# A change to a kernel

A Trainium2 kernel in raw Bass. Each change is traced through the code before it is run; then its result is given, and at the end why.

## The kernel

This version passes the check below. Parts that the changes do not touch are left out, as marked.

~~~python
import concourse.bass as bass
from concourse import mybir
from contextlib import ExitStack
def graph_and_experts(nc, x, src, dst, edge, gnn_w, gnn_b, diff_w, wr, br, wgate, bgate,
                      w1, w3, w2, coef, paths, ctrl, f1, f2, out):
    F32, BF16, I32 = mybir.dt.float32, mybir.dt.bfloat16, mybir.dt.int32
    ALU, ACT, AX = mybir.AluOpType, mybir.ActivationFunctionType, mybir.AxisListType
    P = 128
    N, D = x.shape
    H = N // P
    KC = D // P
    E = src.shape[0]
    T = E // P
    NP = coef.shape[0]
    U = 32
    NS = D // U
    G = wr.shape[1]
    EX = wgate.shape[1]
    HC = w2.shape[0] // P
    STEPS = diff_w.shape[0] - 1
    TG = 16
    NG = N // TG
    ES = ctrl.shape[1]
    FC = f2.shape[0] // P
    EQ = ES // FC
    FE = P // EQ
    PH = P // TG
    ROWQ = 4
    RQ = P // ROWQ
    EQX = EX // ROWQ
    QF = FC // EQ
    GR = 32 // TG
    NR = P // 32
    BLOCKS = [10, 14, 10]
    FIRST = [0, 10, 24]
    KEPT = [8, 6, 4]
    PT = 4
    PE_TILES = 8
    PT2 = [k - PT for k in KEPT]
    ROW_PATHS = -(-NP // 3)
    COL_PATHS = -(-NP // 6)
    assert NS ** 6 <= 2 ** 24
    LEAD, REST_LEAD = 6, 11
    NB = len(BLOCKS)
    QT = -(-PE_TILES // 4)
    BMAX = max(BLOCKS)
    LATE = FIRST[2]
    SLOTS = 12
    OWN_SLOTS, XN_SLOTS, PART_SLOTS = 5, 2, 3
    DR = 5
    BEHIND = 14
    DIRECT = [0, 8, 0]
    FREE_SLOTS = 2
    SPLIT = 8
    KEPT_AT = BLOCKS[2] - KEPT[2] - (BLOCKS[2] - SPLIT)
    SPLIT_ROWS = 2
    OH_A, OH_B = 7, 9
    STEP_W = N + 2
    assert sum(BLOCKS) == T and STEPS == 3
    with ExitStack() as ctx:
        def sb(name, shape, dt=F32):
            return ctx.enter_context(nc.sbuf_tensor(name, shape, dt))
        def sem(name):
            return ctx.enter_context(nc.semaphore(name))
        psum = ctx.enter_context(nc.psum_tensor("psum", [P, 8 * 512], F32))
        bank = [psum[:, i * 512:(i + 1) * 512] for i in range(8)]
        def product_sums(room, n, k):
            b = room.bitcast(mybir.dt.uint8).rearrange("p (s e) -> p s e", e=4 * n)
            return b[:, bass.ds(k, 1), :].rearrange("p o e -> p (o e)").bitcast(F32)
        def path_sums(k):
            return product_sums(psum[:, 4 * 512:], PT * U, k)
        def more_sums(b, k):
            return product_sums(psum[:, 0:NS * PT2[b] * U], PT2[b] * U, k)
# ... lines 74 to 96 left out
        xn_rows = nc.dram_tensor("xn_rows", [N, D], F32, kind="Internal").ap()
        big = sb("big", [P, (2 * BLOCKS[0] + BLOCKS[1] + BLOCKS[1] - KEPT[1]) * D + T * STEP_W // 2 + 2 * T + 3 * NP])
        prod = sb("prod", [P, OWN_SLOTS, BMAX, U])
        dst_oh = sb("dst_oh", [P, DR, N])
        xparts = sb("xparts", [P, 3, H, D], BF16)
        ident = sb("ident", [P, P])
        iota_w = sb("iota_w", [P, STEP_W], BF16)
        iota_b = iota_w[:, 0:N]
        node_id = sb("node_id", [P, H])
        zero_b = sb("zero_b", [P, P], BF16)
        tie = sb("tie", [P, P])
        take = carve(sb("row_room", [P, EQ + P // EQ + 2 * PH + GR + 2 * P])[:])
# ... lines 109 to 121 left out
        def extra_slots(room, n):
            return room[:, 0:n * BMAX * U].rearrange("p (s t u) -> p s t u", s=n, u=U)
# ... lines 124 to 129 left out
        def slot(n):
            return slots[n % SLOTS]
        def direct(b, p):
            return p < DIRECT[b]
# ... lines 134 to 140 left out
        x1g = [take([BLOCKS[0], D]), take([BLOCKS[1], D])]
        late_sums = take([BLOCKS[1] - KEPT[1], D])
        sum_room = [take([BLOCKS[0], D]), late_sums]
        step_room = take([T * STEP_W], BF16)
        steps = step_room.rearrange("p (t n) -> p t n", n=STEP_W)
        dst_ohb = step_room[:, 0:T * N].rearrange("p (t n) -> p t n", n=N)
        idx_i = take([2, T], I32)
        path_i = take([NP, 3], I32)[0:1]
        kept_sums = [sum_room[0][:, 0:KEPT[0], :], x1g[1][:, 0:KEPT[1], :], sum_room[0][:, 0:KEPT[2], :]]
        rest_sums = [sum_room[0][:, KEPT[0]:, :], sum_room[1], sum_room[0][:, KEPT[2]:, :]]
        take = carve(x1g[1].rearrange("p t f -> p (t f)"))
        sum_parts = take([SPLIT, 3, D], BF16)
# ... lines 153 to 201 left out
        def load_words(engine, lo, n):
            regs = [engine.alloc_register(f"{engine.engine.name}_word{load_words.made + i}") for i in range(n)]
            load_words.made += n
            engine.load(regs, path_w[0:1, lo:lo + n])
            return [engine.snap(r, donate=True, min_val=0, max_val=NS ** 6 - 1) for r in regs]
        load_words.made = 0
        def moved(engine, value, top):
            reg = engine.alloc_register(f"{engine.engine.name}_moved{load_words.made}")
            load_words.made += 1
            engine.reg_mov(reg, value)
            return engine.snap(reg, donate=True, min_val=0, max_val=top)
        def move_word(engine, words, i):
            words[i] = moved(engine, words[i], NS ** 6 - 1)
        def column(word, field):
            v = word
            if field:
                v = v // NS ** field
            if field < 5:
                v = v % NS
            return nc.s_assert_within(v, 0, NS - 1,
                                      skip_runtime_bounds_check_because="segment numbers are below the segments")
        def segment(ap, seg):
            b = ap.bitcast(mybir.dt.uint8).rearrange("p t (s u) -> p t s u", u=4 * U)
            return b[:, :, bass.ds(seg, 1), :].rearrange("p t o u -> p t (o u)").bitcast(mybir.dt.float32)
        def first_column(words, p):
            return column(words[p % ROW_PATHS], 2 * (p // ROW_PATHS))
        def out_column(words, p):
            return column(words[p % ROW_PATHS], 2 * (p // ROW_PATHS) + 1)
        def single_column(words, p):
            return column(words[p // 6], p % 6)
        def scatter_order(b):
            tiles = [FIRST[b] + i % BLOCKS[b] for i in range(KEPT[b], KEPT[b] + BLOCKS[b])]
            return [(FIRST[b] + i, t) for i, t in enumerate(tiles)]
        def tile_sums(b, t):
            i = t - FIRST[b]
            return kept_sums[b][:, i, :] if i < KEPT[b] else rest_sums[b][:, i - KEPT[b], :]
        def scatter_paths(b):
            n = BLOCKS[b - 1] if b else 0
            return [1 + i * (NP - 4) // n for i in range(n)]
        scatter_tile = {n: t for b in range(NB) for n, t in scatter_order(b)}
        split_tiles = [t for _, t in scatter_order(NB - 1)][BLOCKS[NB - 1] - SPLIT:]
        def gather_bank(t):
            return bank[(0, 1, 2, 4, 5, 6, 7, 3)[t % 8]]
        def sum_banks(b):
            return [4, 5, 6, 7] + list(range(PT2[b]))
        def banks_before(b):
            return sum(len(sum_banks(i)) for i in range(b))
        def rows_bank(q, h):
            return bank[(6, 7, 0, 1, 2, 3, 4, 5)[H * q + h]]
        def y_rows(i):
            k, r = divmod(i, NR)
            return yT[:, 2 * k:2 * k + 2].rearrange("p k c (h r n) -> p h (k c) r n", h=H, r=NR)[:, :, :, r, :]
        def f2_sb(c):
            return f2_lo[:, c, :] if c < 6 else f2_hi[:, c - 6, :]
        x_in, idx_in, w_in, w1_in, w3_in, w2_in = (sem(n) for n in
                                                   ("x_in", "idx_in", "w_in", "w1_in", "w3_in", "w2_in"))
        edge_in = [sem(f"edge_in{b}") for b in range(NB)]
        ctrl_in, f1_in, f2_in, f2b_in, small_in, stored = (sem(n) for n in ("ctrl_in", "f1_in", "f2_in", "f2b_in", "small_in", "stored"))
        bias_in, path_in, packed = sem("bias_in"), sem("path_in"), sem("packed")
        made = sem("made")
        const = sem("const")
        chain = sem("chain")
        var_ready, root_ready = sem("var_ready"), sem("root_ready")
        xn_ready, xn_act, centred = sem("xn_ready"), sem("xn_act"), sem("centred")
        xnT_ps, xnT_a, xnT_v = sem("xnT_ps"), sem("xnT_a"), sem("xnT_v")
        idx_ready, onehot = sem("idx_ready"), sem("onehot")
        steps_v, steps_a, dst_hot = sem("steps_v"), sem("steps_a"), sem("dst_hot")
        shift_v, shift_a = sem("shift_v"), sem("shift_a")
        h_ps, h_ready = sem("h_ps"), sem("h_ready")
        bc_ps, bc_copied, src_made = sem("bc_ps"), sem("bc_copied"), sem("src_made")
        cnt_ps, link_ready, sym_ps, adj_ready = (sem(n) for n in ("cnt_ps", "link_ready", "sym_ps", "adj_ready"))
        cmat_ready, s2_ps, s3_ps, series_ready, series2_ready = (
            sem(n) for n in ("cmat_ready", "s2_ps", "s3_ps", "series_ready", "series2_ready"))
        diff_ps, relu_done = sem("diff_ps"), sem("relu_done")
        logit_ps, route_in, exp_done, tw_ready, twT_ps, twT_ready = (
            sem(n) for n in ("logit_ps", "route_in", "exp_done", "tw_ready", "twT_ps", "twT_ready"))
        up_ps, gated, hid, tw_ps, hid_w, down_ps, x2_ready = (
            sem(n) for n in ("up_ps", "gated", "hid", "tw_ps", "hid_w", "down_ps", "x2_ready"))
        part_a, part_r = sem("part_a"), sem("part_r")
        gat_ps, gathered, gathered_odd = sem("gat_ps"), sem("gathered"), sem("gathered_odd")
        mults, sums, psums = sem("mults"), sem("sums"), sem("psums")
        cleared = [sem(f"cleared{b}") for b in range(NB)]
        block_ps, block_out = sem("block_ps"), sem("block_out")
        scattered, x3_ready = sem("scattered"), sem("x3_ready")
        half_done = sem("half_done")
        hi_done, left_done, mid_done, lo_done = (sem(n) for n in ("hi_done", "left_done", "mid_done", "lo_done"))
        lg_ps, perm_ready, pt_ps, bd_ready, y_ps, y_even = (
            sem(n) for n in ("lg_ps", "perm_ready", "pt_ps", "bd_ready", "y_ps", "y_even"))
        y_odd = sem("y_odd")
        pf_ps, back_ready, in_ps, bd_made, rows_ps, rows_h0, rows_h1, fin = (
            sem(n) for n in ("pf_ps", "back_ready", "in_ps", "bd_made", "rows_ps", "rows_h0", "rows_h1", "fin"))
        xn_out, scaled, dst_made = sem("xn_out"), sem("scaled"), sem("dst_made")
        row_in = [sem(f"row_in{b}") for b in range(NB)]
        rows_hi, rows_left, rows_mid, rows_lo = (sem(n) for n in ("rows_hi", "rows_left", "rows_mid", "rows_lo"))
        bd_ready_a, fin_lo = sem("bd_ready_a"), sem("fin_lo")
        sel_ready, row_masks, res_ps = sem("sel_ready"), sem("row_masks"), sem("res_ps")
        hid_made, hidT_ps = sem("hid_made"), sem("hidT_ps")
        block = ctx.enter_context(nc.Block())
        def by_vector(t):
            return t % 3 == 2
        def halves(ap):
            return ap.rearrange("(h p) f -> p h f", p=P)
        def rows(ap):
            return ap.rearrange("(c p) n -> p c n", p=P)
        edge_v = edge.rearrange("(p t) f -> p t f", p=P)
        @block.sync
        def _(sp):
            sp.dma_start(idx_i[:, 0], src.rearrange("(p t) -> p t", p=P)).then_inc(idx_in, 16)
            sp.dma_start(idx_i[:, 1], dst.rearrange("(p t) -> p t", p=P)).then_inc(idx_in, 16)
            sp.dma_start(xs[:], halves(x)).then_inc(x_in, 16)
            sp.dma_start(w_sb, rows(gnn_w)).then_inc(w_in, 16)
            sp.dma_start(bias_b, gnn_b.rearrange("(o n) -> o n", o=1).broadcast_to([P, D])).then_inc(bias_in, 16)
            sp.dma_start(dw_b, diff_w.rearrange("(o n) -> o n", o=1).broadcast_to([P, STEPS + 1])).then_inc(bias_in, 16)
            sp.dma_start(route_bias[:, 0:G], br.rearrange("(o n) -> o n", o=1).broadcast_to([P, G])).then_inc(small_in, 16)
            sp.dma_start(route_bias[:, G:], bgate.rearrange("(o n) -> o n", o=1).broadcast_to([P, EX])).then_inc(small_in, 16)
            sp.dma_start(w_cat[:, :, 0:G], rows(wr)).then_inc(small_in, 16)
            sp.dma_start(w_cat[:, :, G:], rows(wgate)).then_inc(small_in, 16)
            sp.dma_start(coef_b[:], coef.rearrange("(o n) -> o n", o=1).broadcast_to([P, NP])).then_inc(small_in, 16)
            sp.dma_start(path_i, paths.rearrange("(o n) k -> o n k", o=1)).then_inc(path_in, 16)
            sp.dma_start(w1_sb, rows(w1)).then_inc(w1_in, 16)
            sp.dma_start(w3_sb, rows(w3)).then_inc(w3_in, 16)
            sp.dma_start(w2_sb, rows(w2)).then_inc(w2_in, 16)
            for b in range(NB - 1):
                t = FIRST[b]
                sp.dma_start(edges[:, t:t + BLOCKS[b], :], edge_v[:, t:t + BLOCKS[b], :]).then_inc(edge_in[b], 16)
            for h in range(H):
                sp.wait_ge(xn_ready, H + h + 2)
                sp.dma_start(xn_rows[h * P:(h + 1) * P, :], xn[:, h, :]).then_inc(xn_out, 16)
            for i, t in enumerate(range(LATE, T, 2)):
                sp.wait_ge(mults, 20 + 8 * i)
                sp.dma_start(edges[:, t:t + 2, :], edge_v[:, t:t + 2, :]).then_inc(edge_in[NB - 1], 16)
            sp.wait_ge(mults, NP * (NB - 1))
            sp.dma_start(ctrl_sb, rows(ctrl)).then_inc(ctrl_in, 16)
            w = f1.shape[1] // 2
            for i in range(2 * KC):
                sp.wait_ge(mults, NP * (NB - 1) + 4 + 5 * i)
                sp.dma_start(f1_sb[:, i // 2, i % 2 * w:(i % 2 + 1) * w], rows(f1)[:, i // 2, i % 2 * w:(i % 2 + 1) * w])\
                    .then_inc(f1_in, 16)
            for i in range(0, 6, 2):
                sp.wait_ge(mults, NP * (NB - 1) + 44 + 3 * i)
                sp.dma_start(f2_lo[:, i:i + 2, :], rows(f2)[:, i:i + 2, :]).then_inc(f2_in, 16)
            sp.wait_ge(mults, NP * NB)
            sp.dma_start(f2_hi, rows(f2)[:, 6:FC, :]).then_inc(f2b_in, 16)
            for i, (h, lo, hi) in enumerate(((0, 0, D), (1, 0, D // 2), (1, D // 2, D))):
                sp.wait_ge(fin, i + 1)
                sp.dma_start(halves(out)[:, h, lo:hi], xs[:, h, lo:hi]).then_inc(stored, 16)
            sp.wait_ge(stored, 16 * 3)
        @block.gpsimd
        def _(pool):
            def eye_of(ap, base, made_at):
                pool.wait_ge(made, made_at)
                return nc.gpsimd.affine_select(out=ap, in_=ap, compare_op=ALU.not_equal, fill=1.0, base=base,
                                               pattern=[[-1, ap.shape[-1]]], channel_multiplier=1)
            nc.gpsimd.memset(ident[:], 0.0).then_inc(made, 1)
            nc.gpsimd.memset(ident_b, 0.0).then_inc(made, 1)
            nc.gpsimd.memset(eye, 0.0).then_inc(made, 1)
            nc.gpsimd.memset(zero_b[:], 0.0).then_inc(const, 1)
            nc.gpsimd.iota(iota_w[:], pattern=[[1, STEP_W]], base=0, channel_multiplier=0,
                           allow_small_or_imprecise_dtypes=True).then_inc(const, 1)
            nc.gpsimd.iota(node_id[:], pattern=[[P, H]], base=0, channel_multiplier=1,
                           allow_small_or_imprecise_dtypes=True).then_inc(const, 1)
            nc.gpsimd.memset(eps[:], 1e-5).then_inc(const, 1)
            eye_of(ident[:], 0, 1).then_inc(const, 1)
# ... lines 365 to 375 left out
            def gather_rows(b):
# ... lines 377 to 380 left out
                for i in range(0 if b else PE_TILES, BLOCKS[b]):
                    if b == 1 and i >= 4:
                        pool.wait_ge(mults, 4 * (i - 3))
                    if b == 2 and i >= 2:
                        pool.wait_ge(mults, NP + 3 * (i - 1))
                    nc.gpsimd.indirect_dma_start(
# ... lines 387 to 394 left out
            nc.gpsimd.iota(tie[:].rearrange("p (g t) -> p g t", t=TG), pattern=[[0, PH], [1, TG]], base=0,
                           channel_multiplier=0, allow_small_or_imprecise_dtypes=True).then_inc(sel_ready, 1)
            se_v = select.rearrange("k (c g e) -> k c g e", g=PH, e=EQ)
            for h in range(H):
# ... lines 399 to 406 left out
        def _(act):
            def root_of_variance(n, h):
                act.wait_ge(var_ready, H * n + h + 1)
                nc.scalar.activation(root[:, h:h + 1], mv[:, h, 1:2], ACT.Sqrt, bias=eps[:]).then_inc(root_ready, 1)
            def normalise_first(n, of):
                act.wait_ge(centred, n)
                nc.scalar.activation(xn[:, 0, :], of[:, 0, :], ACT.Identity, bias=shift[:], scale=rstd[:, 0:1]).then_inc(xn_act, 1)
            def copy_xnT(stage, to, h):
                act.wait_ge(xnT_ps, (0, 2, 5)[stage] + h + 1)
                chunks = KC if stage == 0 or h == 0 else KC // 2
                nc.scalar.activation(to[:, 0:chunks, h * P:(h + 1) * P],
                                     bank[h][:, 0:chunks * P].rearrange("p (c n) -> p c n", n=P), ACT.Copy).then_inc(xnT_a, 1)
            act.wait_ge(const, 4)
            def copy_broadcast(lo, hi):
                for q in range(lo, hi):
                    n = min(4, PE_TILES - 4 * q) * P
                    act.wait_ge(bc_ps, q + 1)
                    nc.scalar.activation(src_bc[:, q * 512:q * 512 + n], bank[6 + q % 2][:, 0:n], ACT.Copy)\
                        .then_inc(bc_copied, 1)
            nc.scalar.activation(root[:, H:H + 1], eps[:], ACT.Sqrt)
            scalar_tiles = [t for t in range(T) if not by_vector(t)]
            def make_steps(lo, hi):
                for t in scalar_tiles[lo:hi]:
                    nc.scalar.activation(steps[:, t, :], iota_w[:], ACT.Sign, bias=idx_f[:, 2, t:t + 1], scale=-1.0)\
                        .then_inc(steps_a, 1)
            act.wait_ge(idx_ready, 3)
            make_steps(0, 8)
            for h in range(H):
                root_of_variance(0, h)
            copy_broadcast(0, 2)
            make_steps(8, 12)
            for h in range(H):
                copy_xnT(0, xnT, h)
            make_steps(12, T)
            copy_broadcast(2, QT)
            act.wait_ge(cnt_ps, 1)
            nc.scalar.activation(shifted[:, 0, :], bank[4][:, 1:N + 1], ACT.Copy).then_inc(shift_a, 1)
            act.wait_ge(xnT_a, 2)
            for h in range(H):
                act.wait_ge(diff_ps, h + 1)
                nc.scalar.activation(xn[:, h, :], bank[6 + h], ACT.Relu, scale=rinv[:, h, :]).then_inc(relu_done, 1)
            root_of_variance(1, 0)
            normalise_first(1, xs)
            root_of_variance(1, 1)
            for h in range(H):
                copy_xnT(1, xnT, h)
            act.wait_ge(route_in, 1)
            nc.scalar.activation(small[:, 0:40], small[:, 0:40], ACT.Exp).then_inc(exp_done, 1)
            for c in range(HC):
                act.wait_ge(up_ps, c + 1)
                if c >= 2:
                    act.wait_ge(hid, c - 1)
                nc.scalar.activation(gate[c % 2], bank[2 + c % 4][:, 0:N], ACT.Silu).then_inc(gated, 1)
            act.wait_ge(packed, 3)
            words = load_words(act, ROW_PATHS, COL_PATHS)
            act.wait_ge(dst_hot, T)
            for n in range(DR):
                nc.scalar.activation(dst_oh[:, n, :], dst_ohb[:, scatter_tile[n], :], ACT.Copy).then_inc(dst_made, 1)
            nc.scalar.activation(root[:, H:H + 1], eps[:], ACT.Sqrt)
            for h in range(H):
                root_of_variance(2, h)
                act.wait_ge(xn_ready, H + h + 2)
                nc.scalar.activation(xparts[:, 0, h, :], xn[:, h, :], ACT.Copy).then_inc(part_a, 1)
                act.wait_ge(part_r, 2 * h + 1)
                nc.scalar.activation(xparts[:, 1, h, :], rest[:, h, :], ACT.Copy).then_inc(part_a, 1)
            def copy_gathered(t):
                act.wait_ge(gat_ps, t + 1)
                nc.scalar.activation(x1g[0][:, t, :], gather_bank(t), ACT.Copy).then_inc(gathered, 1)
            def one_hot(n):
                act.wait_ge(scattered, n - DR + 1)
                nc.scalar.activation(dst_oh[:, n % DR, :], dst_ohb[:, scatter_tile[n], :], ACT.Copy).then_inc(dst_made, 1)
            def scattered_at(n):
                b = max(i for i in range(NB) if FIRST[i] <= n)
                return NP * (b + 1) + scatter_paths(b + 1)[n - FIRST[b]]
            def scale(n):
                b, p = n // NP, n % NP
                if p == DIRECT[b]:
                    act.wait_ge(edge_in[b], 16 if b < NB - 1 else 16 * (BLOCKS[b] // 2))
                if b and (p % 6 == 0 or p == DIRECT[b]):
                    move_word(act, words, p // 6)
                if n == FREE_SLOTS:
                    act.wait_ge(xn_out, 16 * H)
                if n == FREE_SLOTS + XN_SLOTS:
                    act.wait_ge(part_r, 2 * H)
                if n == OWN_SLOTS + XN_SLOTS:
                    act.wait_ge(gat_ps, PE_TILES)
                if n >= SLOTS:
                    act.wait_ge(psums, n + 1 - SLOTS)
                    act.wait_ge(sums, n + 1 - SLOTS)
                nc.scalar.activation(slot(n)[:, 0:BLOCKS[b], :],
                                     segment(edges[:, FIRST[b]:FIRST[b] + BLOCKS[b], :], single_column(words, p)),
                                     ACT.Copy, scale=coef_b[:, p:p + 1]).then_inc(scaled, 1)
            def copy_sums(b, lo, hi):
                if b >= 2:
                    act.wait_ge(scattered, FIRST[b - 1])
                for i, q in enumerate(sum_banks(b)[lo:hi], lo):
                    act.wait_ge(block_ps, banks_before(b) + i + 1)
                    if i < PT:
                        nc.scalar.activation(
                            kept_sums[b][:, 0:PT, i * P:(i + 1) * P].rearrange("p t (k u) -> p k t u", u=U),
                            bank[q].rearrange("p (k t u) -> p k t u", t=PT, u=U), ACT.Copy).then_inc(block_out, 1)
                    else:
                        w = D // PT2[b]
                        nc.scalar.activation(
                            kept_sums[b][:, PT:KEPT[b], (i - PT) * w:(i - PT + 1) * w].rearrange("p t (k u) -> p k t u", u=U),
                            bank[q].rearrange("p (k t u) -> p k t u", t=PT2[b], u=U), ACT.Copy).then_inc(block_out, 1)
            act.wait_ge(small_in, 16 * 5)
            for n in range(FREE_SLOTS + XN_SLOTS):
                scale(n)
            for t in range(0, PE_TILES, 2):
                copy_gathered(t)
            for n in range(FREE_SLOTS + XN_SLOTS, NP * NB):
                b, p = n // NP, n % NP
                if b == 1 and p == 0:
                    copy_sums(0, 0, 8)
                if b == 2 and p == 0:
                    act.wait_ge(scattered, FIRST[1])
                    for i in range(BLOCKS[b] - KEPT[b]):
                        nc.scalar.activation(rest_sums[b][:, i, :], zero_b[:, 0:1].broadcast_to([P, D]), ACT.Copy)\
                            .then_inc(cleared[b], 1)
                for m in range(DR, T - SPLIT):
                    if scattered_at(m - DR) + BEHIND == n:
                        one_hot(m)
                if not direct(b, p):
                    scale(n)
                if b == 2 and p == LEAD - 1:
                    copy_sums(1, 0, PT)
                if b == 2 and p == REST_LEAD - 1:
                    copy_sums(1, PT, 8)
            for m in range(DR, T - SPLIT):
                if scattered_at(m - DR) + BEHIND >= NP * NB:
                    one_hot(m)
            act.wait_ge(sums, NP * NB)
            act.wait_ge(scattered, FIRST[2])
            kept_banks = len(sum_banks(NB - 1))
            for i in range(SPLIT + 1):
                if i == KEPT_AT:
                    act.wait_ge(block_out, banks_before(NB))
                if i < SPLIT:
                    nc.scalar.activation(sum_parts[:, i, 0, :], tile_sums(NB - 1, split_tiles[i]), ACT.Copy).then_inc(hi_done, 1)
                if i:
                    act.wait_ge(left_done, i)
                    nc.scalar.activation(sum_parts[:, i - 1, 1, :], tile_sums(NB - 1, split_tiles[i - 1]), ACT.Copy)\
                        .then_inc(mid_done, 1)
                    if i < KEPT_AT:
                        copy_sums(NB - 1, (i - 1) * kept_banks // (KEPT_AT - 1), i * kept_banks // (KEPT_AT - 1))
            def keep_x3(h):
                if h:
                    act.wait_ge(xn_ready, 2 * H + 2)
                nc.scalar.activation(xs[:, h, :], bank[2 + h], ACT.Copy).then_inc(x3_ready, 1)
            root_of_variance(3, 0)
            normalise_first(2, psum[:, 2 * 512:4 * 512].rearrange("p (h d) -> p h d", h=H))
            root_of_variance(3, 1)
            for h in range(H):
                copy_xnT(2, xnT2, h)
            for h in range(H):
                keep_x3(h)
            act.wait_ge(row_masks, 3)
            act.wait_ge(pt_ps, GR)
            nc.scalar.activation(perm_r[:, :, :, 1, :].rearrange("p h c e -> p (h c) e"),
                                 bank[6][:, 0:P].rearrange("p (c e) -> p c e", e=EQ), ACT.Copy, scale=pair_of[:, 1:2])\
                .then_inc(bd_ready_a, 1)
            for i in range(0, H * NR, 2):
                act.wait_ge(y_ps, i + 1)
                nc.scalar.activation(y_rows(i), bank[i].rearrange("p (h a n) -> p h a n", h=H, n=GR * EQ), ACT.Copy).then_inc(y_even, 1)
            def keep_hidden(k):
                act.wait_ge(hidT_ps, k + 1)
                nc.scalar.activation(hid_bd[:, 8 * k:8 * k + 8, :].rearrange("p c n -> p (c n)"), bank[4 + k], ACT.Copy)\
                    .then_inc(bd_made, 1)
            keep_hidden(0)
            def row_high(q, h):
                act.wait_ge(rows_ps, H * q + h + 1)
                nc.scalar.activation(row_parts[:, q, h, 0, :], rows_bank(q, h), ACT.Copy).then_inc(rows_hi, 1)
            def row_middle(q, h):
                act.wait_ge(rows_left, H * q + h + 1)
                nc.scalar.activation(row_parts[:, q, h, 1, :], row_left[:, q, h, :], ACT.Copy).then_inc(rows_mid, 1)
            def keep_rows(q):
                act.wait_ge(rows_ps, H * q + 1)
                nc.scalar.activation(made_rows[:, q - SPLIT_ROWS, 0, :], rows_bank(q, 0), ACT.Copy).then_inc(rows_h0, 1)
# ... lines 586 to 597 left out
        def _(dve):
            links = [0]
            lns = [0]
            def link(ins):
                links[0] += 1
                ins.then_inc(chain, 1)
                dve.wait_ge(chain, links[0])
            def variance(h, of=xs[:]):
                link(nc.vector.bn_stats(out=stats[:, h, :], in_=of[:, h, :]))
                nc.vector.bn_aggr(out=mv[:, h, :], in_=stats[:, h, :]).then_inc(var_ready, 1)
            def normalise(h, of=xs[:]):
                lns[0] += 1
                dve.wait_ge(root_ready, lns[0])
                link(nc.vector.reciprocal(rstd[:, h:h + 1], root[:, h:h + 1]))
                nc.vector.tensor_scalar(xn[:, h, :], of[:, h, :], mv[:, h, 0:1], rstd[:, h:h + 1],
                                        ALU.subtract, ALU.mult).then_inc(xn_ready, 1)
            def centre():
                lns[0] += 1
                dve.wait_ge(root_ready, lns[0])
                link(nc.vector.reciprocal(rstd[:, 0:1], root[:, 0:1]))
                nc.vector.scalar_tensor_tensor(out=shift[:], in0=mv[:, 0, 0:1], scalar=-1.0, in1=rstd[:, 0:1],
                                               op0=ALU.mult, op1=ALU.mult).then_inc(centred, 1)
            def copy_xnT(stage, to):
                dve.wait_ge(xnT_ps, (0, 2, 5)[stage] + 3)
                nc.vector.tensor_copy(to[:, KC // 2:, P:2 * P], bank[7][:, 0:KC // 2 * P].rearrange("p (c n) -> p c n", n=P))\
                    .then_inc(xnT_v, 1)
            def one_hots(lo, hi):
                for t in range(lo, hi):
                    nc.vector.tensor_scalar(src_oh[:, t, :], iota_b, idx_f[:, 0, t:t + 1], None, ALU.is_equal)\
                        .then_inc(onehot, 1)
                    if by_vector(t):
                        nc.vector.tensor_scalar(steps[:, t, :], iota_w[:], idx_f[:, 2, t:t + 1], None, ALU.is_le)\
                            .then_inc(steps_v, 1)
            def dst_one_hots(lo, hi):
                for t in range(lo, hi):
                    nc.vector.tensor_scalar(dst_ohb[:, t, :], iota_b, idx_f[:, 1, t:t + 1], None, ALU.is_equal)\
                        .then_inc(dst_hot, 1)
            dve.wait_ge(idx_in, 32)
# ... lines 636 to 654 left out
            def src_one_hots(lo, hi):
                for q in range(lo, hi):
                    n = min(4, PE_TILES - 4 * q) * P
                    dve.wait_ge(bc_copied, q + 1)
                    for h in range(H):
                        nc.vector.tensor_scalar(src_t[:, h, q * 512:q * 512 + n], src_bc[:, q * 512:q * 512 + n],
                                                node_id[:, h:h + 1], None, ALU.is_equal).then_inc(src_made, 1)
# ... lines 662 to 705 left out
            R = H * (1 + G)
            sm = [0]
            def room(n):
                v = small[:, sm[0]:sm[0] + n]
                sm[0] += n
                return v
# ... lines 712 to 724 left out
            def pairs():
                return room(R * G * G).rearrange("p (r i j) -> p r i j", i=G, j=G)
# ... lines 727 to 763 left out
                def part(lo, n):
                    return path_w[:, lo:lo + n].rearrange("o (n k) -> o n k", k=1)
# ... lines 766 to 783 left out
            def hidden(c):
                dve.wait_ge(gated, c + 1)
                nc.vector.tensor_tensor(hT[:, c, :], gate[c % 2], bank[2 + c % 4][:, N:2 * N], ALU.mult).then_inc(hid, 1)
# ... lines 787 to 801 left out
            def fold(to, of, k):
                return nc.vector.tensor_reduce(to.rearrange("p (e o) -> p e o", o=1), of.rearrange("p (a e) -> p e a", e=k), AX.X,
                                               ALU.add)
            def count_runs(to, of, k):
                return nc.vector.tensor_reduce(to.rearrange("p (e o) -> p e o", o=1), of.rearrange("p (e a) -> p e a", e=k), AX.X,
                                               ALU.add)
# ... lines 808 to 837 left out
            def multiply(n):
                b, p = divmod(n, NP)
                if b and p < ROW_PATHS:
                    words[b][p] = moved(dve, words[b - 1][p], NS ** 6 - 1)
                if b and p % 6 == 0 and direct(b, p):
                    words[b][ROW_PATHS + p // 6] = moved(dve, words[b - 1][ROW_PATHS + p // 6], NS ** 6 - 1)
                tiles, xg = BLOCKS[b], x1g[b % 2]
# ... lines 845 to 853 left out
                if direct(b, p):
                    if n >= SLOTS:
                        dve.wait_ge(psums, n + 1 - SLOTS)
                    i2 = single_column(words[b][ROW_PATHS:], p)
                    nc.vector.scalar_tensor_tensor(
# ... lines 859 to 863 left out
            def add(n):
                b, p = divmod(n, NP)
                if p == 0:
                    dve.wait_ge(mults, n + 1)
                    dve.wait_ge(cleared[b], (1, 2, BLOCKS[b] - KEPT[b])[b])
                if n:
                    dve.wait_ge(sums, n)
                v = segment(rest_sums[b], out_column(words[b], p))
                nc.vector.tensor_tensor(v, v, slot(n)[:, KEPT[b]:BLOCKS[b], :], ALU.add).then_inc(sums, 1)
            multiply(0)
            for n in range(NP * NB):
# ... lines 875 to 925 left out
            def row_rest(q, h):
                dve.wait_ge(rows_hi, H * q + h + 1)
                nc.vector.tensor_tensor(row_left[:, q, h, :], rows_bank(q, h), row_parts[:, q, h, 0, :], ALU.subtract)\
                    .then_inc(rows_left, 1)
            def row_low(q, h):
                dve.wait_ge(rows_mid, H * q + h + 1)
                nc.vector.tensor_tensor(row_parts[:, q, h, 2, :], row_left[:, q, h, :], row_parts[:, q, h, 1, :], ALU.subtract)\
                    .then_inc(rows_lo, 1)
            def keep_rows(q):
                dve.wait_ge(rows_ps, H * q + 2)
                nc.vector.tensor_copy(made_rows[:, q - SPLIT_ROWS, 1, :], rows_bank(q, 1)).then_inc(rows_h1, 1)
# ... lines 937 to 951 left out
        def _(pe):
            mm = nc.tensor.matmul
            def keep_warm(to, n):
                for _ in range(n):
                    mm(to[:, 0:N], zero_b[:], iota_b, start=True, stop=True)
            def transpose_xn(stage):
                for h in range(H):
                    if stage:
                        keep_warm(bank[5], ((22, 4), (8, 5))[stage - 1][h])
                    if stage and h == 0:
                        pe.wait_ge(xn_act, stage)
                    else:
                        pe.wait_ge(xn_ready, (h + 1, H + 1, 2 * H + 2)[stage])
                    for kc in range(KC):
                        apart = stage and h and kc >= KC // 2
                        to = bank[7][:, (kc - KC // 2) * P:(kc - KC // 2 + 1) * P] if apart else bank[h][:, kc * P:(kc + 1) * P]
                        last = nc.tensor.transpose(to, xn[:, h, kc * P:(kc + 1) * P], ident[:])
                        if kc == KC - 1 or stage and h and kc == KC // 2 - 1:
                            last.then_inc(xnT_ps, 1)
            def wait_xnT(stage, h, kc):
                if kc == 0:
                    pe.wait_ge(xnT_a, H * stage + h + 1)
                if stage and h and kc == KC // 2:
                    pe.wait_ge(xnT_v, stage)
            pe.wait_ge(const, 2)
# ... lines 977 to 979 left out
            def broadcast(q):
                if q >= 2:
                    pe.wait_ge(bc_copied, q - 1)
                for t in range(4 * q, min(4 * q + 4, PE_TILES)):
                    last = mm(bank[6 + q % 2][:, (t % 4) * P:(t % 4 + 1) * P], src_b[:, t:t + 1].broadcast_to([P, P]),
                              ident_b, start=True, stop=True)
                last.then_inc(bc_ps, 1)
            def count(lo, hi):
                for t in range(lo, hi):
                    pe.wait_ge(onehot, t + 1)
                    if by_vector(t):
                        pe.wait_ge(steps_v, sum(by_vector(i) for i in range(t + 1)))
                    else:
                        pe.wait_ge(steps_a, sum(not by_vector(i) for i in range(t + 1)))
                    for h in range(H):
                        last = mm(bank[4 + h][:, 0:STEP_W], src_oh[:, t, h * P:(h + 1) * P], steps[:, t, :],
                                  start=t == 0, stop=t == T - 1)
                if hi == T:
                    last.then_inc(cnt_ps, 1)
# ... lines 999 to 1004 left out
            def project(h, lo, hi):
                for kc in range(lo, hi):
                    last = mm(bank[2 + h], xnT[:, kc, h * P:(h + 1) * P], w_sb[:, kc, :], start=kc == 0, stop=kc == KC - 1)
                if hi == KC:
                    last.then_inc(h_ps, 1)
            def square(to, left, right, done, ready):
                for h in range(H):
                    for c in range(H):
                        pe.wait_ge(ready, c + 1)
                        last = mm(to[:, h * N:(h + 1) * N], left[:, c, h * P:(h + 1) * P], right[:, c, :],
                                  start=c == 0, stop=c == H - 1)
                last.then_inc(done, 1)
# ... lines 1017 to 1023 left out
            for h in range(H):
                for c in range(H):
                    o = bank[0][:, h * N + c * P:h * N + (c + 1) * P]
                    mm(o, ident_b, link_b[:, h, c * P:(c + 1) * P], start=True, stop=False)
                    last = mm(o, link_b[:, c, h * P:(h + 1) * P], ident_b, start=False, stop=True)
            last.then_inc(sym_ps, 1)
            project(0, 3, KC)
# ... lines 1031 to 1053 left out
            for c in range(HC):
# ... lines 1055 to 1065 left out
                    last.then_inc(twT_ps, 1)
                if c == 5:
                    pe.wait_ge(twT_ready, ROWQ)
                    pe.wait_ge(sel_ready, 1)
                    for i in range(HC // ROWQ):
                        for j in range(ROWQ):
                            last = mm(bank[(0, 1, 6, 7)[j]][:, i * N:(i + 1) * N],
                                      spread[j * RQ:j * RQ + EX, 2 * i:2 * i + 2, :].rearrange("k e n -> k (e n)"),
                                      twT[j * RQ:j * RQ + EX, :], start=True, stop=True)
                            if i == HC // ROWQ - 1:
                                last.then_inc(tw_ps, 1)
            pe.wait_ge(w2_in, 16)
            for h in range(H):
                for c in range(HC):
                    if h == 0 and c % 2 == 0:
                        pe.wait_ge(hid_w, c // 2 + 1)
                    last = mm(bank[2 + h], hT[:, c, h * P:(h + 1) * P], w2_sb[:, c, :], start=c == 0, stop=c == HC - 1)
                last.then_inc(down_ps, 1)
            def gather_part(t, h, k):
                last = mm(gather_bank(t), src_t[:, h, t * P:(t + 1) * P], xparts[:, k, h, :],
                          start=h == 0 and k == 0, stop=h == H - 1 and k == 2)
                if h == H - 1 and k == 2:
                    last.then_inc(gat_ps, 1)
            def scatter(b, n, t):
                if n == FIRST[b]:
                    pe.wait_ge(sums, NP * (b + 1))
                if t == FIRST[b] or n == 0:
                    pe.wait_ge(block_out, banks_before(b + 1))
                if n == 0:
                    for h in range(H):
                        mm(bank[2 + h], ident[:], xs[:, h, :], start=True, stop=False)
                pe.wait_ge(dst_made, n + 1)
                for h in range(H):
                    last = mm(bank[2 + h], dst_oh[:, n % DR, h * P:(h + 1) * P], tile_sums(b, t), start=False, stop=False)
                last.then_inc(scattered, 1)
            def scatter_split(i, h):
                pe.wait_ge(lo_done, i + 1)
                for k in range(3):
                    last = mm(bank[2 + h], dst_ohb[:, split_tiles[i], h * P:(h + 1) * P], sum_parts[:, i, k, :],
                              start=False, stop=i == SPLIT - 1 and k == 2)
                if i == SPLIT - 1:
                    last.then_inc(half_done, 1)
            pe.wait_ge(src_made, 2 * QT)
            pe.wait_ge(part_a, 2)
            pe.wait_ge(part_r, 2)
            pe.wait_ge(x2_ready, 1)
            for t in range(8):
                if t == 7:
                    pe.wait_ge(x2_ready, H)
                for k in range(3):
                    gather_part(t, 0, k)
            pe.wait_ge(part_a, 3)
            for t in range(8):
                gather_part(t, 1, 0)
            pe.wait_ge(part_a, 4)
            pe.wait_ge(part_r, 4)
            for t in range(8):
                gather_part(t, 1, 1)
                gather_part(t, 1, 2)
            pe.wait_ge(packed, 3)
            words = load_words(pe, ROW_PATHS + COL_PATHS, COL_PATHS)
            for b in range(NB):
                scatters = scatter_order(b - 1) if b else []
                scatter_at = scatter_paths(b)
                if b == 0:
                    pe.wait_ge(gathered, PE_TILES // 2)
                    pe.wait_ge(gathered_odd, PE_TILES // 2)
                for i, q in enumerate(sum_banks(b)):
                    if b:
                        pe.wait_ge(block_out, banks_before(b - 1) + i + 1)
                    mm(bank[q], zero_b[:], dst_ohb[:, 0:2, :].rearrange("p t n -> p (t n)"), start=True, stop=False)
                    for _ in range(2 if b else 0):
                        mm(bank[4][:, 0:N], zero_b[:], iota_b, start=False, stop=False, skip_group_check=True)
                for p in range(NP):
                    if b and p % 6 == 0:
                        move_word(pe, words, p // 6)
                    to = single_column(words, p)
                    pe.wait_ge(mults, NP * b + p + 1)
                    product = slot(NP * b + p)
                    last = mm(path_sums(to), ident[:], product[:, 0:PT].rearrange("p t u -> p (t u)"),
                              start=False, stop=False, skip_group_check=True)
                    if KEPT[b] > PT:
                        last = mm(more_sums(b, to), ident[:], product[:, PT:KEPT[b]].rearrange("p t u -> p (t u)"),
                                  start=False, stop=False, skip_group_check=True)
                    last.then_inc(psums, 1)
                    if KEPT[b] > PT and b and p % 2:
                        mm(bank[4][:, 0:N], zero_b[:], iota_b, start=False, stop=False, skip_group_check=True)
                    if p in scatter_at:
                        scatter(b - 1, *scatters[scatter_at.index(p)])
                for q in sum_banks(b):
                    mm(bank[q], zero_b[:], dst_ohb[:, 0:2, :].rearrange("p t n -> p (t n)"), start=False, stop=True).then_inc(block_ps, 1)
            pe.wait_ge(sums, NP * NB)
            for n, t in scatter_order(NB - 1)[:BLOCKS[NB - 1] - SPLIT]:
                scatter(NB - 1, n, t)
            for i in range(SPLIT - 2):
                for h in range(H):
                    scatter_split(i, h)
            for h in range(H):
                for i in range(SPLIT - 2, SPLIT):
                    scatter_split(i, h)
            transpose_xn(2)
            pe.wait_ge(ctrl_in, 16)
            keep_warm(bank[5], 3)
            wait_xnT(2, 0, 0)
            for kc in range(KC):
                for h in range(H):
                    if h:
                        wait_xnT(2, h, kc)
                    last = mm(bank[4][h * ES:(h + 1) * ES, 0:P], ctrl_sb[:, kc, :], xnT2[:, kc, h * P:(h + 1) * P],
                              start=kc == 0, stop=kc == KC - 1)
            last.then_inc(lg_ps, 1)
            keep_warm(bank[7], 11)
            pe.wait_ge(perm_ready, 1)
            for k in range(GR):
                nc.tensor.transpose(bank[5 + k][:, 0:P], permT, ident[:]).then_inc(pt_ps, 1)
            keep_warm(bank[7], 5)
            pe.wait_ge(bd_ready, 1)
            pe.wait_ge(bd_ready_a, 1)
            pe.wait_ge(x3_ready, H)
            for kc in range(KC):
                for h in range(H):
                    for r in range(NR):
                        at = (H * h + kc % 2) * P
                        last = mm(bank[NR * (kc // 2) + r][:, at:at + P], xn[32 * r:32 * r + 32, h, kc * P:(kc + 1) * P],
                                  perm_r[32 * r:32 * r + 32, h].rearrange("p c g e -> p (c g e)"), start=True, stop=True)
                        if kc % 2 and h == H - 1:
                            last.then_inc(y_ps, 1)
            pe.wait_ge(y_even, 1)
            pe.wait_ge(y_odd, 1)
            pe.wait_ge(perm_ready, 2)
            for q in range(QF):
                for h in range(H):
                    last = mm(bank[h][:, q * P:(q + 1) * P], select[h * ES:(h + 1) * ES, q * P:(q + 1) * P],
                              permT_b[h * ES:(h + 1) * ES, :], start=True, stop=True)
                    if q == QF - 1:
                        last.then_inc(pf_ps, 1)
            pe.wait_ge(y_even, NR // 2)
            mm(bank[2], zero_b[:], select, start=True, stop=False)
            pe.wait_ge(y_odd, NR // 2)
            pe.wait_ge(f1_in, 16 * 2 * KC)
            def transpose_hidden(k):
                pe.wait_ge(hid_made, k + 1)
                for i in range(EQ):
                    last = nc.tensor.transpose(bank[4 + k][:, i * P:(i + 1) * P], hid_x[:, k, i, :], ident[:])
                last.then_inc(hidT_ps, 1)
            def hidden_in(k, i, lo, hi):
                for kc in range(lo, hi):
                    for j in range(2):
                        c = 8 * k + 2 * i + j
                        last = mm(bank[2 + k][64 * j:64 * j + 64, i * P:(i + 1) * P], yT[:, kc, c, :],
                                  f1_sb[:, kc, c * P:(c + 1) * P], start=k > 0 and kc == 0, stop=k > 0 and kc == KC - 1, skip_group_check=True)
                return last
            for i in range(EQ):
                hidden_in(0, i, 0, KC // 2)
            pe.wait_ge(y_even, H * NR // 2)
            pe.wait_ge(y_odd, H * NR // 2)
            for i in range(EQ):
                hidden_in(0, i, KC // 2, KC)
            mm(bank[2], zero_b[:], select, start=False, stop=True).then_inc(in_ps, 1)
            for i in range(EQ):
                if i == EQ // 2:
# ... lines 1227 to 1232 left out
            for q in range(QF):
# ... lines 1234 to 1236 left out
                for h in range(H):
                    for j in range(EQ):
                        c = EQ * q + j
                        last = mm(rows_bank(q, h)[j * FE:(j + 1) * FE, :], hid_bd[:, c, h * FE:(h + 1) * FE], f2_sb(c),
                                  start=True, stop=True)
                    last.then_inc(rows_ps, 1)
            for h, lo, hi in ((0, 0, D), (1, 0, D // 2), (1, D // 2, D)):
                to = bank[6 + h if lo == 0 else 0][:, 0:hi - lo]
                for q in range(SPLIT_ROWS):
                    pe.wait_ge(rows_lo, H * q + h + 1)
                    for k in range(3):
                        mm(to, back_b[:, h, q, :], row_parts[:, q, h, k, lo:hi], start=q == 0 and k == 0, stop=False)
                for q in range(QF - SPLIT_ROWS):
                    pe.wait_ge((rows_h0, rows_h1)[h], q + 1)
                    last = mm(to, back[:, h, q, :], made_rows[:, q, h, lo:hi], start=False, stop=q == QF - SPLIT_ROWS - 1)
                last.then_inc(res_ps, 1)
def kernel(**inputs):
# ... lines 1254 to 1257 left out
    E, D, HID = a["L0_ffn_W1"].shape
# ... lines 1259 to 1267 left out
    arrays = {k: np.ascontiguousarray(v) for k, v in arrays.items()}
    nc = bacc.Bacc("TRN2", target_bir_lowering=False, num_devices=1)
    args = [nc.dram_tensor(f"in_{k}", v.shape, mybir.dt.from_np(v.dtype), kind="ExternalInput").ap()
            for k, v in arrays.items()]
    out = nc.dram_tensor("out", a["x"].shape, mybir.dt.float32, kind="ExternalOutput").ap()
# ... lines 1273 to 1276 left out
~~~

## The check

Each version is built for the chip and then run in the instruction-level simulator with its race detector on. The run must end, and the outputs must be finite and agree with the reference within bounds. A version can fail by a data race, a semaphore race, a deadlock, NaN or inf, wrong values, a read of memory that it has not written, or a refusal by the build. The simulator fills memory that was never written with NaN and refuses most reads of bytes that still belong to an earlier tile.

## Change 1, to the kernel above

~~~diff
--- before.py
+++ after.py
@@ -281,7 +281,7 @@
         gat_ps, gathered, gathered_odd = sem("gat_ps"), sem("gathered"), sem("gathered_odd")
         mults, sums, psums = sem("mults"), sem("sums"), sem("psums")
         cleared = [sem(f"cleared{b}") for b in range(NB)]
-        block_ps, block_out = sem("block_ps"), sem("block_out")
+        block_out = sem("block_out")
         scattered, x3_ready = sem("scattered"), sem("x3_ready")
         half_done = sem("half_done")
         hi_done, left_done, mid_done, lo_done = (sem(n) for n in ("hi_done", "left_done", "mid_done", "lo_done"))
@@ -500,7 +500,7 @@
                 if b >= 2:
                     act.wait_ge(scattered, FIRST[b - 1])
                 for i, q in enumerate(sum_banks(b)[lo:hi], lo):
-                    act.wait_ge(block_ps, banks_before(b) + i + 1)
+                    act.wait_ge(psums, NP * (b + 1))
                     if i < PT:
                         nc.scalar.activation(
                             kept_sums[b][:, 0:PT, i * P:(i + 1) * P].rearrange("p t (k u) -> p k t u", u=U),
@@ -1133,9 +1133,9 @@
                 for i, q in enumerate(sum_banks(b)):
                     if b:
                         pe.wait_ge(block_out, banks_before(b - 1) + i + 1)
-                    mm(bank[q], zero_b[:], dst_ohb[:, 0:2, :].rearrange("p t n -> p (t n)"), start=True, stop=False)
+                    mm(bank[q], zero_b[:], dst_ohb[:, 0:2, :].rearrange("p t n -> p (t n)"), start=True, stop=True)
                     for _ in range(2 if b else 0):
-                        mm(bank[4][:, 0:N], zero_b[:], iota_b, start=False, stop=False, skip_group_check=True)
+                        mm(bank[4][:, 0:N], zero_b[:], iota_b, start=False, stop=True, skip_group_check=True)
                 for p in range(NP):
                     if b and p % 6 == 0:
                         move_word(pe, words, p // 6)
@@ -1143,17 +1143,15 @@
                     pe.wait_ge(mults, NP * b + p + 1)
                     product = slot(NP * b + p)
                     last = mm(path_sums(to), ident[:], product[:, 0:PT].rearrange("p t u -> p (t u)"),
-                              start=False, stop=False, skip_group_check=True)
+                              start=False, stop=True, skip_group_check=True)
                     if KEPT[b] > PT:
                         last = mm(more_sums(b, to), ident[:], product[:, PT:KEPT[b]].rearrange("p t u -> p (t u)"),
-                                  start=False, stop=False, skip_group_check=True)
+                                  start=False, stop=True, skip_group_check=True)
                     last.then_inc(psums, 1)
                     if KEPT[b] > PT and b and p % 2:
-                        mm(bank[4][:, 0:N], zero_b[:], iota_b, start=False, stop=False, skip_group_check=True)
+                        mm(bank[4][:, 0:N], zero_b[:], iota_b, start=False, stop=True, skip_group_check=True)
                     if p in scatter_at:
                         scatter(b - 1, *scatters[scatter_at.index(p)])
-                for q in sum_banks(b):
-                    mm(bank[q], zero_b[:], dst_ohb[:, 0:2, :].rearrange("p t n -> p (t n)"), start=False, stop=True).then_inc(block_ps, 1)
             pe.wait_ge(sums, NP * NB)
             for n, t in scatter_order(NB - 1)[:BLOCKS[NB - 1] - SPLIT]:
                 scatter(NB - 1, n, t)
~~~

### Trace

1. The diff, hunk by hunk.
   - Semaphore `block_ps` is no longer declared.
   - `copy_sums` waits for `psums >= NP * (b + 1)` instead of `block_ps >= banks_before(b) + i + 1`. It reads `bank[q]` for `sum_banks(b)` and writes `kept_sums`.
   - The opening zero matmul of each bank, and the two fillers on bank 4, get `stop=True`.
   - Product matmuls into `path_sums` and `more_sums`, and the odd-path filler on `bank[4][:, 0:N]`, get `stop=True`.
   - The closing zero matmuls, which incremented `block_ps`, are removed.

2. Names. The printed uses of `block_ps` were the declaration, one wait and one increment, and all three are gone. `block_out` keeps its name and its ACT increments. Printed code leaves no dangling reference.

3. Values of the new wait. `last.then_inc(psums, 1)` fires once per path, so block b ends at `NP * (b + 1)`: NP, 2NP, 3NP. Only TensorE increments it in the printed code. The wait is a lower bound and asks for no value that is never reached. For b=0 the copy stands at ACT's n=NP and needs products 0 to NP-1, whose `scale` calls are already issued. For b=1 the first half stands at n=2NP+5, after all scales of block 1. No new cycle arises, since the old closing matmuls also stood after those same psums increments.

4. Does the increment on the last product cover the earlier ones? The Trainium skill's TensorE page says matmuls start and complete in program order. The increment sits on the `more_sums` matmul for b=0 and b=1, and on `path_sums` for b=2, where KEPT=4=PT. All product writes at or before that instruction are therefore complete.

5. Banks. `sum_banks(0)` is 4,5,6,7,0,1,2,3. `sum_banks(1)` is 4,5,6,7,0,1, as PT2=2. `sum_banks(2)` is 4,5,6,7. Scatters write banks 2 and 3, which block 1 and block 2 do not copy. In block 0 the scatters have not begun (`scatters` is empty, `scatter_paths(0)` is empty). So a scatter trailing the last increment cannot hit a bank being copied.

6. Accumulation flags. The opening matmul keeps `start=True`, which clears the bank's bits and writes zeros over all 512 columns. Later matmuls have `start=False` and add where the bit is set. The Trainium skill's PSUM page says `last_mm` has no observable effect, so `stop=True` in the middle does not lose a sum. The products already carried `skip_group_check=True`. The removed closing matmuls added only zeros, so values do not depend on them.

7. What does TensorE issue after the last psums increment of a block, now that the closers are gone? The printed order is:
   `last.then_inc(psums, 1)`
   `if KEPT[b] > PT and b and p % 2:`
   `mm(bank[4][:, 0:N], zero_b[:], iota_b, start=False, stop=True, skip_group_check=True)`
   - b=0: the `b` term is false, so no filler.
   - b=2: KEPT is 4, not above PT, so no filler.
   - b=1: KEPT is 6, so a filler follows every odd p.
   For b=1 and p=1 the filler is followed by further psums increments and is covered by them. In the middle, p=31 is covered by p=32. For the last path p=NP-1, the filler exists when NP is even, and it follows the increment that takes psums to 2NP.

8. Is NP even? It is `coef.shape[0]`, and its value is not printed. The sync queue waits for `NP * (NB - 1) + 44 + 3 * i` with i up to 4, thus 2NP+56, ahead of `NP * NB`; that suggests at least about 56 paths. A path count such as 64 fits these numbers well. Parity is not proved by a printed line, but an even count is by far the likelier one.

9. What does ACT do at that moment? At b=2, p=5 it calls `copy_sums(1, 0, PT)`. With i=0, q=4 it waits `psums >= 2 * NP`, then reads all 512 columns of bank 4. The filler of p=NP-1 writes columns 0 to 255 of bank 4 on all 128 partitions. Is there any other wait that places it first?
   - `scale(2NP+5)` waits psums and sums up to 2NP-6: too early.
   - The `scattered >= FIRST[1]` wait at p=0 of block 2 is for the ten scatters of block 0, the last at p = 1 + 9(NP-4)//10, about 55 for 64 paths, before the filler.
   - `b >= 2` excludes the scattered wait inside `copy_sums(1)`.
   - `one_hot` waits concern scatters that have been issued earlier; block 1's own scatters follow the next block's openings, which wait for `block_out` from this very copy.
   Nothing orders the filler against the read. Before the change, the closer on bank 4 came after the filler in program order and carried `block_ps`, which closed exactly this gap.

10. Does adding zeros excuse it? The access is still a TensorE write to a bank and quadrants that ScalarE reads. The PSUM page calls any such overlap a collision, and a race detector compares ordering, not values. The filler streams 256 columns directly after the incrementing matmul, so ACT, if it is already waiting, can start within its duration.

11. Remaining places. Block 1's opening of bank 4 waits `block_out >= 1`, and its two fillers in the first trip follow that copy. Block 2's opening waits `block_out >= 9`, after the bank 4 copy of block 1. Block 2's copies at psums 3NP have no trailing write to banks 4 to 7; its final scatters go to banks 2 and 3, and `scatter` still waits for `block_out`.

12. Weighing. The semaphore counts, flags and bank reuse hold. The uncovered access is the last filler of block 1 on bank 4 against ACT's first copy of block 1, present if NP is even. Values would probably stay right, so the expected first report is an unordered write and read in PSUM. The residual chance of passing lies with an odd NP. The forecast is a data race.

Verdict before the run: it fails with a data race (chance of passing: 13 in 100).

### Result

The version failed with a data race.

~~~text
PsumBankConflict: PSUM bank conflict (core 0): Activation READ(psum) and the earlier PE WRITE(psum) both use PSUM bank 4, partitions 0-31, and nothing orders them: the earlier instruction is PE instruction #634 and engine Activation is only synchronized with PE instructions through #633.
Prior Instruction I-8848 :  PE Matmult out=[dt.float32@psum_set+2048:[[4096, 128], [1, 256]]] in=[dt.bfloat16@iota_w_set:[[258, 128], [1, 256]], dt.bfloat16@zero_b_set:[[128, 128], [1, 128]]] start_tensor_calc=False stop_tensor_calc=True tile_size=(128, 128) tile_position=(0, 0) 
Current Instruction I-1724 : ACT Activation wait:S[psums]>=128 out=[dt.float32@big_set+5120:[[26150, 128], [32, 4], [512, 4], [1, 32]]] in=[dt.float32@psum_set+2048:[[4096, 128], [1, 512]], 0, 1, 0] func=ActivationFunctionType.Copy  update:S[block_out]++1
~~~

## Trying a fix

Steps 7 to 9 found this: PE #634 is the bank 4 filler behind #633, block 1's last product, and `psums>=128` covers only #633. The value 128 is 2 * NP, so NP is 64 and p=63 is odd. That final filler has to go.

~~~diff
--- before.py
+++ after.py
@@ -1149,5 +1149,5 @@
                                   start=False, stop=True, skip_group_check=True)
                     last.then_inc(psums, 1)
-                    if KEPT[b] > PT and b and p % 2:
+                    if KEPT[b] > PT and b and p % 2 and p < NP - 1:
                         mm(bank[4][:, 0:N], zero_b[:], iota_b, start=False, stop=True, skip_group_check=True)
                     if p in scatter_at:
~~~

Block 1's last filler is now at p=61, before the products whose increments take `psums` to 127 and 128, so the wait covers every write to the copied banks. The filler added only zeros, and no count changes. Block 2 has no such filler, and its openings wait for `block_out`. The remaining risk is a fault that this early stop hid, such as in the block 2 copies; it looks small. Chance of passing: 91 in 100.

The patched version passed the check.

The patched version passed the check, which confirms the cause within what the check sees; it was not run on a chip. The patch cures the fault: no write to a copied bank now follows block 1's last `psums` increment before that bank's copy. It gives up one zero-adding filler. "That final filler has to go" is too strong: putting the p=63 increment on the filler itself would also order it.

## Why change 1 failed

The deciding rule comes from the message and the Trainium skill's PSUM page: accesses of two engines to one bank and quadrant must be ordered. Before the change, the closing matmul on that bank stood after the filler and carried `block_ps`. On a chip an overlap raises `PSUM_COLLISION` and mostly gives the reader wrong data, even though the filler adds zeros. Whether the two overlap on a given chip run was not tested; nothing forbids it.

The trace in hindsight. The forecast was right, and by the true cause. Step 7 decided it by asking what PE issues after the last increment, and step 9 showed that no other wait covers the filler. Recounted with NP=64: `scale(2NP+5)` waits for 122, and the last block 0 scatter is at p=55. Two side remarks are false and do not bear on the verdict. Step 11 says of block 2 that `scatter` still waits for `block_out`, but that wait needs `t == FIRST[b]` or `n == 0`, and block 2's two `scatter` calls have n = 24 and 25 with t = 28 and 29. The printed wait for block 2's copies is ACT's `act.wait_ge(block_out, banks_before(NB))` at `KEPT_AT`. Step 11 also says that block 2's copies have no trailing write to banks 4 to 7, but `transpose_xn(2)` later writes bank 5 through `keep_warm(bank[5], ...)` and bank 7 through its transposes, and the matmuls before `lg_ps` write bank 4. These writes come after the split scatters and their `lo_done` waits; the increments of `lo_done` are in left-out lines. Step 8 rested on a guess, since NP's value is not printed; the message settles it as 64, thus even. The pass of the patched version rules out a further fault that this check sees, consistent with steps 3, 5 and 6.

To carry over. When a closing instruction's semaphore is replaced by an earlier per-step one, list every instruction the engine issues after the last earlier increment, zero-adding fillers included, and compare the PSUM banks and quadrants that they access with those that the waiter accesses; for each match, either some other wait must order the two, or the increment goes on the trailing instruction itself, or that instruction goes.
